# A change to a kernel

A Trainium2 kernel in raw Bass. Each change is traced through the code before it is run; then its result is given, and at the end why.

## The inputs

The reference program's inputs, by name, type and shape:

~~~text
r_dense_t: float32 [512, 256]
ids: int32 [512, 26]
tbl_0: float32 [1000, 64]
tbl_1: float32 [125000, 64]
tbl_2: float32 [1000, 64]
tbl_3: float32 [12500, 64]
tbl_4: float32 [12500, 64]
tbl_5: float32 [12500, 64]
tbl_6: float32 [1000, 64]
tbl_7: float32 [12500, 64]
tbl_8: float32 [1000, 64]
tbl_9: float32 [1250, 64]
tbl_10: float32 [125000, 64]
tbl_11: float32 [1250, 64]
tbl_12: float32 [1250, 64]
tbl_13: float32 [1000, 64]
tbl_14: float32 [1000, 64]
tbl_15: float32 [1250, 64]
tbl_16: float32 [1000, 64]
tbl_17: float32 [1250, 64]
tbl_18: float32 [125000, 64]
tbl_19: float32 [1000, 64]
tbl_20: float32 [1250, 64]
tbl_21: float32 [1000, 64]
tbl_22: float32 [12500, 64]
tbl_23: float32 [1000, 64]
tbl_24: float32 [1000, 64]
tbl_25: float32 [1000, 64]
W_top1: float32 [768, 512]
b_top1: float32 [512]
W_top2: float32 [512, 256]
b_top2: float32 [256]
W_top3: float32 [256, 1]
L0_rec_Wd: float32 [128, 256]
L0_rec_gd: float32 [128]
L0_rec_bd: float32 [128]
L0_rec_Ws: float32 [128, 64]
L0_rec_gs: float32 [128]
L0_rec_bs: float32 [128]
L0_rec_Wsi: float32 [32, 26]
L0_rec_gsi: float32 [32]
L0_rec_bsi: float32 [32]
L0_rec_Wl: float32 [512, 528]
L0_rec_gl: float32 [512]
L0_rec_bl: float32 [512]
~~~

## The kernel

This version passes the check below. Parts that the changes do not touch are left out, as marked.

~~~python
from contextlib import ExitStack
import numpy as np
import concourse.bass as bass
from concourse import mybir
ALU = mybir.AluOpType
ACT = mybir.ActivationFunctionType
AX = mybir.AxisListType
F32 = mybir.dt.float32
I32 = mybir.dt.int32
P = 128
VOCAB = [1000, 125000, 1000, 12500, 12500, 12500, 1000, 12500, 1000, 1250, 125000, 1250, 1250, 1000,
         1000, 1250, 1000, 1250, 125000, 1000, 1250, 1000, 12500, 1000, 1000, 1000]
NF = len(VOCAB)
D = 64
EW = 128
PR = 32
B = 512
CHUNKS = B // P
HALF = P // 2
TILES = HALF * NF // P
QUARTERS = 4
QB = HALF // QUARTERS
SLOTS = CHUNKS * QUARTERS
SPAN = 6
MAXD = 512
USED = 384
DENSE = 256
H1 = 512
H2 = 256
BANDS = 4
BAND = PR // BANDS
MOMENTS = PR + 2
KU = USED // P
KD = DENSE // P
EPS = 1e-5
def pair_pieces():
    pieces, at = [], 0
    for band in (0, 1, 3, 2):
        pair, end = BAND * BAND * band, PR * BAND
        while pair < end:
            number = min(end - pair, P - at % P)
            pieces.append((at // P, at % P, band, pair, number))
            at, pair = at + number, pair + number
    assert at % P == 0
    return pieces
PIECES = pair_pieces()
KZ = PIECES[-1][0] + 1
MOVES = 16 * (len(PIECES) + 1)
def first_sample(t):
    return P * t // NF
def tiles_of(q):
    end = [-(-(q1 + 1) * QB * NF // P) for q1 in range(QUARTERS)]
    begin = end[q - 1] if q else 0
    return begin, end[q] - begin
def mix_parts(q):
    parts = []
    for t in range(TILES):
        lo = max(q * QB, first_sample(t))
        hi = min((q + 1) * QB, (P * (t + 1) - 1) // NF + 1)
        if lo < hi:
            parts.append((t, lo - first_sample(t), lo - q * QB, hi - lo))
    return parts
PACK = {}
# ... lines 64 to 67 left out
PACKED = max(end for _, end in PACK.values())
PAIR_PACK = {}
# ... lines 70 to 73 left out
PAIR_COLUMNS = max(end for _, end in PAIR_PACK.values())
def tower(nc, table, ids, offs, small, row_w, owner, dense_t, wd_t, pairs, wl, w1, w2, z_dram, s_dram, out):
    with ExitStack() as ctx:
        def sb(name, shape, dt=F32):
            return ctx.enter_context(nc.sbuf_tensor(name, shape, dt))
        def psum(name, shape):
            return ctx.enter_context(nc.psum_tensor(name, shape, F32))
        def sem(name):
            return ctx.enter_context(nc.semaphore(name))
        turn_ps = psum("turn_ps", [P, 512])
        quad_ps = psum("quad_ps", [P, 512])
        mix_ps = psum("mix_ps", [P, 512])
# ... lines 86 to 89 left out
        dense_ps = [o_ps[:], o_turn_ps[:], dots_ps[:], mix_ps[:]]
        bl_ps = o_turn_ps
        xsum_ps = proj_ps[:, 1, :]
        moment_ps = o_ps[0:MOMENTS, :]
        o_last_ps = turn_ps
        h1_ps = [quad_ps[:], mix_ps[:], proj_ps[:, 0, :], proj_ps[:, 1, :]]
        h2_ps = [o_ps[:], dots_ps[:]]
        h2_last_ps = o_turn_ps
        y_ps = turn_ps[:, 0:CHUNKS]
        ids_sb = sb("ids_sb", [P, CHUNKS * TILES * 2], I32)
        offs_sb = sb("offs_sb", [P, CHUNKS * TILES * 2], I32)
        rows_sb = sb("rows_sb", [P, CHUNKS * TILES * 2], I32)
        e_rows = sb("e_rows", [P, TILES, 2 * D])
        e_unit = sb("e_unit", [P, TILES, 2 * D])
        e_cols = sb("e_cols", [P, 2, 4 * P])
        e_prod = sb("e_prod", [P, 4 * 2, D])
        var_n = sb("var_n", [P, 8])
        std_n = sb("std_n", [P, 8])
        rstd_n = sb("rstd_n", [P, 8])
        f_sb = sb("f_sb", [P, 2, 2, 512])
        y_sq = sb("y_sq", [P, 2 * QB, PR])
        var_p = sb("var_p", [P, 2 * QB])
        std_p = sb("std_p", [P, 2 * QB])
        rstd_p = sb("rstd_p", [P, 2 * QB])
        feats = sb("feats", [P, 2, 2 * QB, PR + 2])
# ... lines 115 to 120 left out
        small_sb = sb("small_sb", [P, PACKED])
        eye_sb, ws_sb, wsi_sb, gs_sb, gd_sb, bd_sb, gl_sb, bl_sb, b1_sb, b2_sb, w3_sb = (
            small_sb[:, begin:end] for begin, end in PACK.values())
        pairs_sb = sb("pairs_sb", [P, PAIR_COLUMNS])
# ... lines 125 to 163 left out
        o_var = sb("o_var", [P, 1])
        o_std = sb("o_std", [P, 1])
        o_rstd = sb("o_rstd", [P, 1])
        o_unit = sb("o_unit", [P, USED])
        o_sb = sb("o_sb", [P, KU, B])
        h1_dense = sb("h1_dense", [P, H1 // P, B])
        h1_sb = sb("h1_sb", [P, H1 // P, B])
        h2_sb = sb("h2_sb", [P, H2 // P, B])
        y_out = sb("y_out", [P, CHUNKS])
        ids_in, small_in, mixw_in, dense_in = sem("ids_in"), sem("small_in"), sem("mixw_in"), sem("dense_in")
        w1_in, wl_in, w2_in, out_done = sem("w1_in"), sem("wl_in"), sem("w2_in"), sem("out_done")
        pairs_in, w1_dense_in = sem("pairs_in"), sem("w1_dense_in")
        gathered = [sem(f"gathered{q}") for q in range(QUARTERS)]
        rows_ready = sem("rows_ready")
        consts = sem("consts")
        prep_dve, prep_pe, prep_act = sem("prep_dve"), sem("prep_pe"), sem("prep_act")
        turned, cols_ready, quad_done, var_ready, std_ready, unit_ready = (
            sem(n) for n in ("turned", "cols_ready", "quad_done", "var_ready", "std_ready", "unit_ready"))
        mixed, f_ready, projected, sq_ready, ssq_ready, stdp_ready = (
            sem(n) for n in ("mixed", "f_ready", "projected", "sq_ready", "ssq_ready", "stdp_ready"))
        y_ready, x_placed, dotted, z_saved, z_moved, z_last_moved = (
            sem(n) for n in ("y_ready", "x_placed", "dotted", "z_saved", "z_moved", "z_last_moved"))
        chain = sem("chain")
        prod_done, rstdn_done, rstdp_done = (sem(n) for n in ("prod_done", "rstdn_done", "rstdp_done"))
        xsum_done, xsum_saved, pick_ready, moment_done, moment_saved, moment_ready = (
            sem(n) for n in ("xsum_done", "xsum_saved", "pick_ready", "moment_done", "moment_saved", "moment_ready"))
        o_done, osq_done, ovar_done, ostd_done, orstd_done, o_scaled, o_turned, o_saved, x_ready, moments_ready = (
            sem(n) for n in ("o_done", "osq_done", "ovar_done", "ostd_done", "orstd_done", "o_scaled", "o_turned",
                             "o_saved", "x_ready", "moments_ready"))
        wl_summed, z_out = sem("wl_summed"), sem("z_out")
        bl_done, b1_ready, dense_done, dense_saved, wl_mean_ready, wl_ready, w1_ready, h1_summed = (
            sem(n) for n in ("bl_done", "b1_ready", "dense_done", "dense_saved", "wl_mean_ready", "wl_ready",
                             "w1_ready", "h1_summed"))
        h1_done, h1_ready, h2_done, h2_ready, top_done, y_done = (
            sem(n) for n in ("h1_done", "h1_ready", "h2_done", "h2_ready", "top_done", "y_done"))
        block = ctx.enter_context(nc.Block())
        def slots(eng, stages, extra=()):
            latest = max(late for late, _ in stages)
            def slot(chunk, q, s=None):
                for late, stage in stages:
                    if s is None or 0 <= s - late < SLOTS:
                        stage(chunk + (q - late) // QUARTERS, (q - late) % QUARTERS)
                for after, work in extra:
                    if s == after:
                        work()
            peeled = -(-latest // QUARTERS) * QUARTERS
            for s in range(peeled):
                slot(s // QUARTERS, s % QUARTERS, s)
            with eng.Fori(peeled // QUARTERS, CHUNKS) as chunk:
                for q in range(QUARTERS):
                    slot(chunk, q)
            for s in range(SLOTS, SLOTS + latest):
                slot(s // QUARTERS, s % QUARTERS, s)
        def wait(eng, semaphore, count):
            if not isinstance(count, int) or count > 0:
                eng.wait_ge(semaphore, count)
        def with_last(stage):
            def of_chunk(chunk, q):
                if q == QUARTERS - 1:
                    stage(chunk)
            return of_chunk
        def is_last(chunk):
            return isinstance(chunk, int) and chunk == CHUNKS - 1
        def in_loop(stage):
            return with_last(lambda chunk: None if isinstance(chunk, int) else stage(chunk))
        @block.sync
        def _(sp):
            sp.dma_start(ids_sb[:], ids).then_inc(ids_in, 16)
            sp.dma_start(offs_sb[:], offs).then_inc(ids_in, 16)
            sp.dma_start(small_sb[:], small).then_inc(small_in, 16)
            sp.dma_start(wd_sb[:], wd_t).then_inc(dense_in, 16)
            sp.dma_start(dense_sb[:], dense_t).then_inc(dense_in, 16)
            sp.dma_start(w1_sb[:, KU:KU + KD, :], w1[:, KU:KU + KD, :]).then_inc(w1_dense_in, 16)
            sp.dma_start(row_w_sb[:], row_w).then_inc(mixw_in, 16)
            sp.dma_start(owner_sb[:], owner).then_inc(mixw_in, 16)
            sp.dma_start(pairs_sb[:], pairs).then_inc(pairs_in, 16)
            sp.wait_ge(gathered[0], 32 * tiles_of(0)[1])
            sp.dma_start(w1_sb[:, 0:KU, :], w1[:, 0:KU, :]).then_inc(w1_in, 16)
            for q in range(1, QUARTERS):
                sp.wait_ge(gathered[q], 32 * tiles_of(q)[1])
                begin, end = (q - 1) * KZ // 3, q * KZ // 3
                sp.dma_start(wl_sb[:, begin:end, :], wl[:, begin:end, :]).then_inc(wl_in, 16)
            sp.dma_start(w2_sb[:], w2).then_inc(w2_in, 16)
            def write_z(chunk):
                sp.wait_ge(z_saved, chunk * QUARTERS + QUARTERS)
                mine = z_mine[:, bass.ds(chunk, 1), :, :]
                sp.dma_start(z_dram[bass.ds(chunk, 1), :, :, :].rearrange("s b p n -> p (s b) n"),
                             mine[:, :, 1:PR + 1, :].rearrange("p s (b c) g -> p (s b) (c g)", b=BANDS)).then_inc(z_out, 16)
                sp.dma_start(s_dram[bass.ds(chunk, 1), :, :].rearrange("s p g -> p (s g)"),
                             mine[:, :, 0, :].rearrange("p s g -> p (s g)")).then_inc(z_out, 16)
                sp.wait_ge(z_out, chunk * 32 + 32)
            def read_z(chunk, pairs_on_rows, semaphore):
                for t, row, band, pair, number in PIECES:
                    sp.dma_start(pairs_on_rows[row:row + number, t, :, :],
                                 z_dram[bass.ds(chunk, 1), band, :, :].rearrange(
                                     "s (k p) (c g) -> (s p c) k g", k=4, g=PR)[pair:pair + number, :, :]
                                 ).then_inc(semaphore, 16)
                sp.dma_start(moments[0:PR, bass.ds(chunk, 1), :, :].rearrange("p s k g -> p (s k) g"),
                             s_dram[bass.ds(chunk, 1), :, :].rearrange("s (k p) g -> p (s k) g", k=4)
                             ).then_inc(semaphore, 16)
            write_z(0)
            read_z(0, z_pairs, z_moved)
            with sp.Fori(1, CHUNKS - 1) as chunk:
                write_z(chunk)
                sp.wait_ge(o_done, chunk)
                sp.wait_ge(moments_ready, chunk)
                read_z(chunk, z_pairs, z_moved)
            write_z(CHUNKS - 1)
            read_z(CHUNKS - 1, z_last, z_last_moved)
            sp.wait_ge(y_done, 1)
            sp.dma_start(out, y_out[:]).then_inc(out_done, 16)
            sp.wait_ge(out_done, 16)
        @block.gpsimd
        def _(pool):
            pool.memset(ones[:], 1.0).then_inc(consts, 1)
            pool.memset(eps[:], EPS).then_inc(consts, 1)
            pool.memset(gram[:], 0.0).then_inc(consts, 1)
            pool.memset(proj_w[:], 0.0).then_inc(consts, 1)
            pool.memset(feats[:, :, :, 0], 1.0).then_inc(consts, 1)
            pool.wait_ge(rows_ready, 1)
            for chunk in range(CHUNKS):
                for q in range(QUARTERS):
                    wait(pool, unit_ready, QUARTERS * (chunk - 1) + q + 1)
                    t0, nt = tiles_of(q)
                    for t in range(t0, t0 + nt):
                        for ab in range(2):
                            col = (chunk * TILES + t) * 2 + ab
                            pool.indirect_dma_start(
                                out=e_rows[:, t, D * ab:D * (ab + 1)], out_offset=None, in_=table,
                                in_offset=bass.IndirectOffsetOnAxis(ap=rows_sb[:, col:col + 1], axis=0),
                            ).then_inc(gathered[q], 16)
        @block.tensor
        def _(pe):
            pe.wait_ge(small_in, 16)
            pe.wait_ge(consts, 5)
            pe.wait_ge(prep_dve, 2)
            pe.matmul(quad_ps[:, 0:PR], ones[0:NF, :], wsi_c[:], start=True, stop=True).then_inc(prep_pe, 1)
            pe.transpose(turn_ps[:, 0:D], ws_c[:], eye_sb[0:D, 0:D]).then_inc(prep_pe, 1)
            pe.wait_ge(prep_act, 2)
            pe.matmul(mix_ps[:, 0:D], ws_rows[:].rearrange("p a d -> p (a d)"), ws_rows[:, 0, :], start=True,
                      stop=True).then_inc(prep_pe, 1)
            pe.wait_ge(prep_act, 3)
            pe.transpose(dots_ps[0:D, 0:EW], ws_grows[:], eye_sb).then_inc(prep_pe, 1)
            pe.wait_ge(dense_in, 32)
            pe.wait_ge(prep_dve, 3)
            for j in range(KD):
                mm = pe.matmul(proj_ps[:, 0, :], wd_c[:, j, :], dense_sb[:, j, :], start=(j == 0), stop=(j == KD - 1))
            mm.then_inc(prep_pe, 1)
            def top_dense(j):
                for c in range(KD):
                    mm = pe.matmul(dense_ps[j], w1_sb[:, KU + c, P * j:P * (j + 1)], dense_sb[:, c, :],
                                   start=(c == 0), stop=(c == KD - 1))
                mm.then_inc(dense_done, 1)
            pe.wait_ge(w1_dense_in, 16)
            top_dense(0)
# ... lines 319 to 322 left out
            def sum_x():
                pe.wait_ge(x_ready, 1)
                pe.matmul(xsum_ps, ones[:], x_sb[:], start=True, stop=True).then_inc(xsum_done, 1)
                pe.wait_ge(dense_saved, H1 // P)
            def top_bl():
                pe.wait_ge(w1_in, 16)
                for j in range(H1 // P):
                    for c in range(KU):
                        mm = pe.matmul(bl_ps[:, j:j + 1], w1_sb[:, c, P * j:P * (j + 1)], bl_sb[:, c:c + 1],
                                       start=(c == 0), stop=(c == KU - 1))
                mm.then_inc(bl_done, 1)
                pe.wait_ge(xsum_saved, 1)
            def weigh_moments(first, number):
                pe.wait_ge(wl_in, 16 * 3)
                pe.wait_ge(pick_ready, 1)
                for c in range(first, first + number):
                    mm = pe.matmul(moment_ps, pick[:, c, :], wl_sb[:, c, :], start=(c == 0), stop=(c == KZ - 1))
                if first + number == KZ:
                    mm.then_inc(moment_done, 1)
            def turn(chunk, q):
                t0, nt = tiles_of(q)
                s = chunk * QUARTERS + q
                pe.wait_ge(gathered[q], chunk * (32 * nt) + 32 * nt)
                wait(pe, cols_ready, s)
                for t in range(nt):
                    mm = pe.transpose(turn_ps[:, P * t:P * (t + 1)], e_rows[:, t0 + t, :], eye_sb)
                mm.then_inc(turned, 1)
            def mix(chunk, q):
                s = chunk * QUARTERS + q
                pe.wait_ge(unit_ready, s + 1)
                wait(pe, f_ready, 2 * s)
                for n, (t, lo, at, number) in enumerate(mix_parts(q)):
                    mm = pe.matmul(mix_ps[:, PR * at:PR * (at + number)], e_unit[:, t, :],
                                   mixw_sb[:, t, lo:lo + number, :].rearrange("k b p -> k (b p)"),
                                   start=(n == 0), stop=(n == len(mix_parts(q)) - 1), skip_group_check=True)
                mm.then_inc(mixed, 1)
            def quad(chunk, q):
                _, nt = tiles_of(q)
                s = chunk * QUARTERS + q
                pe.wait_ge(cols_ready, s + 1)
                wait(pe, var_ready, s)
                for t in range(nt):
                    mm = pe.matmul(quad_ps[:, P * t:P * (t + 1)], e_cols[:, q % 2, P * t:P * (t + 1)], gram[:],
                                   start=True, stop=True)
                mm.then_inc(quad_done, 1)
            def dots(chunk, q):
                s = chunk * QUARTERS + q
                pe.wait_ge(y_ready, 2 * s + 2)
                pe.wait_ge(x_placed, s + 1)
                wait(pe, z_saved, s)
                for g in range(2 * QB // 4):
                    for k in range(4):
                        f = feats[:, q % 2, 4 * g + k, :]
                        mm = pe.matmul(dots_ps[PR * k:PR * (k + 1), (PR + 1) * g:(PR + 1) * (g + 1)], f[:, 2:PR + 2],
                                       f[:, 0:PR + 1], start=True, stop=True)
                mm.then_inc(dotted, 1)
            def project(chunk, q):
                s = chunk * QUARTERS + q
                for ab in range(2):
                    wait(pe, y_ready, 2 * s - 1 + ab)
                    pe.wait_ge(f_ready, 2 * s + ab + 1)
                    pe.matmul(proj_ps[:, ab, :], proj_w[:], f_sb[:, q % 2, ab, :], start=True,
                              stop=True).then_inc(projected, 1)
                if isinstance(s, int) and s == SLOTS - 2:
                    top_1_early()
            def linear(chunk, part=range(KZ + 1)):
                pe.wait_ge(wl_ready, KZ)
                pe.wait_ge(moment_ready, 1)
                if is_last(chunk):
                    pairs_on_rows, moments_on_rows, bank = z_last, moment_last, o_last_ps
                    pe.wait_ge(z_last_moved, MOVES)
                    pe.wait_ge(cols_ready, SLOTS)
                else:
                    pairs_on_rows, moments_on_rows, bank = z_pairs, moment_cols, o_ps
                    pe.wait_ge(z_moved, chunk * MOVES + MOVES)
                    wait(pe, o_scaled, chunk)
                for c in part:
                    if c < KZ:
                        pe.matmul(bank[:], pairs_on_rows[:, c, :, :].rearrange("p k g -> p (k g)"), wl_sb[:, c, :],
                                  start=(c == 0), stop=False)
                    else:
                        pe.wait_ge(moments_ready, chunk + 1)
                        pe.matmul(bank[:], moments_on_rows[:], moment_w[:], start=False, stop=True).then_inc(o_done, 1)
            def turn_o(chunk):
                pe.wait_ge(o_scaled, chunk + 1)
                wait(pe, o_saved, chunk)
                for j in range(KU):
                    mm = pe.transpose(o_turn_ps[:, P * j:P * (j + 1)], o_unit[:, P * j:P * (j + 1)], eye_sb)
                mm.then_inc(o_turned, 1)
            def top_1(j, first, number):
                for c in range(KU):
                    mm = pe.matmul(h1_ps[j][:, P * first:P * (first + number)], w1_g[:, c, P * j:P * (j + 1)],
                                   o_sb[:, c, P * first:P * (first + number)], start=(c == 0), stop=(c == KU - 1))
                return mm
            def top_1_early():
                pe.wait_ge(w1_ready, 1)
                pe.wait_ge(o_saved, CHUNKS - 2)
                pe.wait_ge(var_ready, SLOTS)
                top_1(0, 0, CHUNKS - 2)
            slots(pe, [(3, project), (1, quad), (0, turn), (2, mix), (4, dots), (8, in_loop(turn_o)), (7, in_loop(linear))],
                  extra=[(1, sum_x), (1, top_bl), (3, lambda: weigh_moments(0, 3)),
                         (4, lambda: weigh_moments(3, KZ - 3)), (SLOTS + 2, lambda: linear(CHUNKS - 2, range(0, 3)))])
            pe.wait_ge(w1_ready, 1)
            pe.wait_ge(w2_in, 16)
            pe.wait_ge(o_saved, CHUNKS - 2)
            linear(CHUNKS - 2, range(3, KZ + 1))
            for j in range(1, H1 // P - 1):
                top_1(j, 0, CHUNKS - 2)
            turn_o(CHUNKS - 2)
            top_1(H1 // P - 1, 0, CHUNKS - 2)
            pe.wait_ge(o_saved, CHUNKS - 1)
            for j in range(H1 // P):
                top_1(j, CHUNKS - 2, 1).then_inc(h1_done, 1)
            linear(CHUNKS - 1)
            def top_2(first, number, turn, part=range(H1 // P)):
                for c in part:
                    pe.wait_ge(h1_ready, H1 // P * turn + c + 1)
                    for j in range(H2 // P):
                        to = (h2_last_ps[:, P * j:P * (j + 1)] if turn else h2_ps[j][:, P * first:P * (first + number)])
                        mm = pe.matmul(to, w2_sb[:, c, P * j:P * (j + 1)],
                                       h1_sb[:, c, P * first:P * (first + number)],
                                       start=(c == 0 and not (turn and j)),
                                       stop=(c == H1 // P - 1), skip_group_check=True)
                        if c == H1 // P - 1:
                            mm.then_inc(h2_done, 1)
            def top_3(first, number, turn):
                pe.wait_ge(h2_ready, H2 // P * (turn + 1))
                for chunk in range(first, first + number):
                    for c in range(H2 // P):
                        mm = pe.matmul(y_ps[:, chunk:chunk + 1], h2_sb[:, c, P * chunk:P * (chunk + 1)], w3_sb[:, c:c + 1],
                                       start=(c == 0), stop=(c == H2 // P - 1))
                return mm
            pe.wait_ge(z_saved, SLOTS)
            top_2(0, CHUNKS - 1, 0, range(0, 2))
            turn_o(CHUNKS - 1)
# ... lines 458 to 466 left out
        def _(act):
# ... lines 468 to 476 left out
            act.wait_ge(prep_pe, 2)
            act.copy(ws_rows[:], turn_ps[:, 0:D].unsqueeze(1).to_broadcast([P, 2, D])).then_inc(prep_act, 1)
            act.activation(ws_grows[:], turn_ps[:, 0:D], ACT.Copy, scale=gs_sb[:, 0:1]).then_inc(prep_act, 1)
            act.wait_ge(prep_pe, 3)
            act.copy(gram[0:D, 0:D], mix_ps[0:D, 0:D])
# ... lines 482 to 489 left out
            for j in range(H1 // P):
                act.wait_ge(dense_done, j + 1)
                act.copy(h1_dense[:, j, :], dense_ps[j]).then_inc(dense_saved, 1)
            def square(chunk, q):
                s = chunk * QUARTERS + q
                wait(act, ssq_ready, s)
                for ab in range(2):
                    act.wait_ge(projected, 2 * s + ab + 1)
                    act.activation(y_sq[:, QB * ab:QB * (ab + 1), :].rearrange("p b q -> p (b q)"),
                                   proj_ps[:, ab, :], ACT.Square).then_inc(sq_ready, 1)
            def save_cols(chunk, q):
                _, nt = tiles_of(q)
                s = chunk * QUARTERS + q
                act.wait_ge(turned, s + 1)
                wait(act, quad_done, s - 1)
                act.copy(e_cols[:, q % 2, 0:P * nt], turn_ps[:, 0:P * nt]).then_inc(cols_ready, 1)
            def save_f(chunk, q):
                s = chunk * QUARTERS + q
                act.wait_ge(mixed, s + 1)
                wait(act, projected, 2 * s - 2)
                for ab in range(2):
                    act.copy(f_sb[0:D, q % 2, ab, :], mix_ps[D * ab:D * (ab + 1), :]).then_inc(f_ready, 1)
            def root_n(chunk, q):
                s = chunk * QUARTERS + q
                act.wait_ge(var_ready, s + 1)
                act.activation(std_n[:], var_n[:], ACT.Sqrt, bias=eps[:, 0:1], scale=1.0 / EW).then_inc(std_ready, 1)
            def root_p(chunk, q):
                s = chunk * QUARTERS + q
                act.wait_ge(ssq_ready, s + 1)
                act.activation(std_p[:], var_p[:], ACT.Sqrt, bias=eps[:, 0:1], scale=1.0 / PR).then_inc(stdp_ready, 1)
            def place_x(chunk, q):
                s = chunk * QUARTERS + q
                act.wait_ge(x_ready, 1)
                wait(act, dotted, s - 1)
                x = x_sb[:].rearrange("p (s k q a i) -> p s k q a i", s=CHUNKS, k=4, q=QUARTERS, a=2)
                for ab in range(2):
                    src = x[:, bass.ds(chunk, 1), :, q, ab, :].rearrange("p s k i -> p (s i) k")
                    last = act.copy(feats[:, q % 2, QB * ab:QB * (ab + 1), 1].rearrange("p (i k) -> p i k", k=4), src)
                last.then_inc(x_placed, 1)
            def save_z(chunk, q):
                s = chunk * QUARTERS + q
                act.wait_ge(dotted, s + 1)
                n = 2 * QB // 4
                act.copy(z_mine[:, bass.ds(chunk, 1), :, n * q:n * (q + 1)].rearrange("p s c g -> p (s c) g"),
                         dots_ps[:, 0:(PR + 1) * n].rearrange("p (g c) -> p c g", c=PR + 1)).then_inc(z_saved, 1)
            def save_xsum():
                act.wait_ge(xsum_done, 1)
                act.copy(moments[PR:PR + 1, :, :, :].rearrange("p s k g -> p (s k g)"),
                         xsum_ps[PR:PR + 1, :]).then_inc(xsum_saved, 1)
            def save_moment_w():
                act.wait_ge(moment_done, 1)
                act.activation(moment_w[:], moment_ps, ACT.Copy, scale=gsi_m[0:MOMENTS, :]).then_inc(moment_saved, 1)
            def gain_wl(first, number):
                act.wait_ge(wl_mean_ready, 1)
                act.wait_ge(moment_done, 1)
                for c in range(first, first + number):
                    act.activation(wl_sb[:, c, :], wl_sb[:, c, :], ACT.Identity, bias=wl_bias[:, c:c + 1],
                                   scale=wl_gain[:, c:c + 1]).then_inc(wl_ready, 1)
            def gain_w1():
                act.wait_ge(w1_in, 16)
                for c in range(KU):
                    last = act.activation(w1_g[:, c, :], w1_sb[:, c, :], ACT.Copy, scale=gl_sb[:, c:c + 1])
                last.then_inc(w1_ready, 1)
            def take_moments(chunk):
                if is_last(chunk):
                    act.wait_ge(z_last_moved, MOVES)
                else:
                    act.wait_ge(z_moved, chunk * MOVES + MOVES)
                    wait(act, o_done, chunk)
                act.copy((moment_last if is_last(chunk) else moment_cols)[:],
                         moments[:, bass.ds(chunk, 1), :, :].rearrange("p s k g -> p (s k g)")
                         ).then_inc(moments_ready, 1)
            def square_o(chunk):
                act.wait_ge(o_done, chunk + 1)
                act.activation(o_sq[:], (o_last_ps if is_last(chunk) else o_ps)[:], ACT.Square).then_inc(osq_done, 1)
            def root_o(chunk):
                act.wait_ge(ovar_done, chunk + 1)
                act.activation(o_std[:], o_var[:], ACT.Sqrt, bias=eps[:, 0:1], scale=1.0 / MAXD).then_inc(ostd_done, 1)
            def scale_o(chunk):
                act.wait_ge(orstd_done, chunk + 1)
                act.activation(o_unit[:], (o_last_ps if is_last(chunk) else o_ps)[:, 0:USED], ACT.Copy, scale=o_rstd[:, 0:1]).then_inc(o_scaled, 1)
            def save_o(chunk):
                act.wait_ge(o_turned, chunk + 1)
                act.copy(o_sb[:, :, :].rearrange("p j (s b) -> p j s b", b=P)[:, :, bass.ds(chunk, 1), :],
                         o_turn_ps[:, 0:USED].rearrange("p (j s b) -> p j s b", s=1, b=P)).then_inc(o_saved, 1)
            slots(act, [(8, in_loop(square_o)), (2, root_n), (3, square), (3, root_p), (8, in_loop(root_o)),
                        (8, in_loop(scale_o)), (0, save_cols), (3, place_x), (2, save_f), (4, save_z), (8, in_loop(save_o)),
                        (6, with_last(lambda chunk: None if is_last(chunk) else take_moments(chunk)))],
                  extra=[(1, save_xsum), (2, gain_w1), (5, save_moment_w), (5, lambda: gain_wl(0, 1)),
                         (6, lambda: gain_wl(1, 2)), (7, lambda: gain_wl(3, KZ - 3))])
            def relu_1(first, number, turn):
                for j in range(H1 // P):
                    act.wait_ge(h1_summed, H1 // P * turn + j + 1)
                    at = slice(P * first, P * (first + number))
                    act.activation(h1_sb[:, j, at], h1_dense[:, j, at], ACT.Relu,
                                   bias=b1_all[:, j:j + 1]).then_inc(h1_ready, 1)
            def relu_2(first, number, turn):
                for j in range(H2 // P):
                    act.wait_ge(h2_done, H2 // P * 2 if turn else j + 1)
                    at = slice(P * first, P * (first + number))
                    act.activation(h2_sb[:, j, at], h2_last_ps[:, P * j:P * (j + 1)] if turn else h2_ps[j][:, at], ACT.Relu, bias=b2_sb[:, j:j + 1]).then_inc(h2_ready, 1)
            square_o(CHUNKS - 2)
            root_o(CHUNKS - 2)
            scale_o(CHUNKS - 2)
            save_o(CHUNKS - 2)
# ... lines 595 to 606 left out
        def _(dve):
            links = [0]
            def link(instruction):
                links[0] += 1
                instruction.then_inc(chain, 1)
                dve.wait_ge(chain, links[0])
            def centre(out, in_, mean, width):
                link(dve.tensor_reduce(mean, in_, AX.X, ALU.add))
                link(dve.tensor_scalar(mean, mean, 1.0 / width, None, ALU.mult))
                return dve.tensor_tensor(out, in_, mean.unsqueeze(2).to_broadcast(list(in_.shape)), ALU.subtract)
# ... lines 617 to 628 left out
            dve.tensor_tensor(mixw_sb[:], row_w_sb[:].unsqueeze(2).to_broadcast(wide),
                              owner_sb[:].unsqueeze(3).to_broadcast(wide), ALU.mult).then_inc(prep_dve, 1)
            dve.wait_ge(prep_act, 7)
            link(dve.reciprocal(x_rstd[:], x_std[:]))
            link(dve.tensor_tensor(x_unit[:], proj_ps[:, 0, :], x_rstd[:], ALU.mult))
            dve.tensor_scalar(x_sb[:], x_unit[:], gd_sb[:, 0:1], bd_sb[:, 0:1], ALU.mult, ALU.add).then_inc(x_ready, 1)
            def variance_p(chunk, q):
                s = chunk * QUARTERS + q
                wait(dve, stdp_ready, s)
                for ab in range(2):
                    dve.wait_ge(sq_ready, 2 * s + ab + 1)
                    last = dve.tensor_reduce(var_p[:, QB * ab:QB * (ab + 1)], y_sq[:, QB * ab:QB * (ab + 1), :], AX.X,
                                             ALU.add)
                last.then_inc(ssq_ready, 1)
            def variance_n(chunk, q):
                t0, nt = tiles_of(q)
                s = chunk * QUARTERS + q
                dve.wait_ge(quad_done, s + 1)
                wait(dve, std_ready, s)
                dve.wait_ge(gathered[q], chunk * (32 * nt) + 32 * nt)
                dve.tensor_tensor(e_prod[:, 0:2 * nt, :].rearrange("p a d -> p (a d)"), quad_ps[:, 0:P * nt],
                                  e_rows[:, t0:t0 + nt, :].rearrange("p t d -> p (t d)"), ALU.mult).then_inc(prod_done, 1)
                dve.wait_ge(prod_done, s + 1)
                dve.tensor_reduce(var_n[:, 0:2 * nt], e_prod[:, 0:2 * nt, :], AX.X, ALU.add).then_inc(var_ready, 1)
            def norm_p(chunk, q):
                s = chunk * QUARTERS + q
                wide = [P, QB, PR]
                dve.wait_ge(stdp_ready, s + 1)
                dve.reciprocal(rstd_p[:], std_p[:]).then_inc(rstdp_done, 1)
                dve.wait_ge(rstdp_done, s + 1)
                wait(dve, dotted, s - 1)
                for ab in range(2):
                    dve.tensor_tensor(feats[:, q % 2, QB * ab:QB * (ab + 1), 2:PR + 2],
                                      proj_ps[:, ab, :].rearrange("p (b q) -> p b q", q=PR),
                                      rstd_p[:, QB * ab:QB * (ab + 1)].unsqueeze(2).to_broadcast(wide),
                                      ALU.mult).then_inc(y_ready, 1)
            def norm_n(chunk, q):
                t0, nt = tiles_of(q)
                s = chunk * QUARTERS + q
                dve.wait_ge(std_ready, s + 1)
                dve.reciprocal(rstd_n[:], std_n[:]).then_inc(rstdn_done, 1)
                dve.wait_ge(rstdn_done, s + 1)
                wait(dve, mixed, s - QUARTERS + 1 + (q < QUARTERS - 1))
                dve.tensor_tensor(e_unit[:, t0:t0 + nt, :].rearrange("p t (a d) -> p (t a) d", d=D),
                                  e_rows[:, t0:t0 + nt, :].rearrange("p t (a d) -> p (t a) d", d=D),
                                  rstd_n[:, 0:2 * nt].unsqueeze(2).to_broadcast([P, 2 * nt, D]),
                                  ALU.mult).then_inc(unit_ready, 1)
            def sum_b1():
                dve.wait_ge(bl_done, 1)
                dve.tensor_tensor(b1_all[:], bl_ps[:, 0:H1 // P], b1_sb, ALU.add).then_inc(b1_ready, 1)
            def mean_wl(first, number):
                dve.wait_ge(wl_in, 16 * 3)
                dve.tensor_reduce(wl_mean[:, first:first + number], wl_sb[:, first:first + number, :], AX.X,
                                  ALU.add).then_inc(wl_summed, 1)
                if first + number == KZ:
                    dve.wait_ge(wl_summed, 2)
                    link(dve.tensor_scalar(wl_mean[:], wl_mean[:], -1.0 / MAXD, None, ALU.mult))
                    dve.tensor_tensor(wl_bias[:], wl_mean[:], wl_gain[:], ALU.mult).then_inc(wl_mean_ready, 1)
            def choose_moments():
                dve.wait_ge(pairs_in, 16)
                shape = [P, KZ, MOMENTS]
                link(dve.tensor_tensor(pick_p[:], is_p.rearrange("p (k m) -> p k m", m=MOMENTS),
                                       bsi_c.unsqueeze(2).to_broadcast(shape), ALU.mult))
                link(dve.tensor_tensor(pick_c[:], is_c.rearrange("p (k m) -> p k m", m=MOMENTS),
                                       bsi_p.unsqueeze(2).to_broadcast(shape), ALU.mult))
                link(dve.tensor_tensor(pick[:], pick_p[:], pick_c[:], ALU.add))
                link(dve.tensor_tensor(one_w[:], bsi_p, bsi_c, ALU.mult))
                dve.tensor_scalar(pick[:, :, MOMENTS - 1], one_w[:], float(EW), None, ALU.mult).then_inc(pick_ready, 1)
                link(dve.tensor_tensor(wl_gain[:], gsi_p, gsi_c, ALU.mult))
            def centre_moment_w():
                dve.wait_ge(moment_saved, 1)
                link(dve.tensor_reduce(moment_mean[:], moment_w[:], AX.X, ALU.add))
                link(dve.tensor_scalar(moment_mean[:], moment_mean[:], 1.0 / MAXD, None, ALU.mult))
                dve.tensor_scalar(moment_w[:], moment_w[:], moment_mean[:, 0:1], None,
                                  ALU.subtract).then_inc(moment_ready, 1)
            def variance_o(chunk):
                dve.wait_ge(osq_done, chunk + 1)
                dve.tensor_reduce(o_var[:], o_sq[:], AX.X, ALU.add).then_inc(ovar_done, 1)
            def invert_o(chunk):
                dve.wait_ge(ostd_done, chunk + 1)
                dve.reciprocal(o_rstd[:], o_std[:]).then_inc(orstd_done, 1)
            slots(dve, [(2, norm_n), (8, in_loop(variance_o)), (3, variance_p), (8, in_loop(invert_o)), (3, norm_p),
                        (1, variance_n)],
                  extra=[(1, choose_moments), (1, sum_b1), (3, lambda: mean_wl(0, 3)), (4, lambda: mean_wl(3, KZ - 3)),
                         (5, centre_moment_w)])
            def add_dense(first, number, turn):
                for j in range(H1 // P):
                    dve.wait_ge(h1_done, H1 // P * turn + j + 1)
                    at = slice(P * first, P * (first + number))
                    dve.tensor_tensor(h1_dense[:, j, at], h1_ps[j][:, at], h1_dense[:, j, at],
                                      ALU.add).then_inc(h1_summed, 1)
            variance_o(CHUNKS - 2)
            invert_o(CHUNKS - 2)
            add_dense(0, CHUNKS - 1, 0)
            variance_o(CHUNKS - 1)
            invert_o(CHUNKS - 1)
            add_dense(CHUNKS - 1, 1, 1)
def kernel(**inputs):
    import concourse.bacc as bacc
    from concourse.bass_utils import run_bass_kernel_spmd
    a = {k: np.asarray(v) for k, v in inputs.items()}
    def by_partition(m):
        return np.ascontiguousarray(m.reshape(-1, P, m.shape[1]).transpose(1, 0, 2))
    def columns(v):
        return np.ascontiguousarray(v.reshape(-1, P).T)
    order = np.arange(B).reshape(CHUNKS, 2, QUARTERS, QB // 4, 4).transpose(0, 4, 2, 1, 3).reshape(-1)
    small = np.zeros((P, PACKED), np.float32)
    def put(name, v):
        begin, end = PACK[name]
        small[:v.shape[0], begin:end] = v
# ... lines 739 to 790 left out
    args = [nc.dram_tensor(f"{name}_dram", v.shape, mybir.dt.from_np(v.dtype), kind="ExternalInput").ap()
            for name, v in arrays.items()]
    args.append(nc.dram_tensor("z_dram", (CHUNKS, BANDS, P, BAND * PR), F32).ap())
    args.append(nc.dram_tensor("s_dram", (CHUNKS, P, PR), F32).ap())
    args.append(nc.dram_tensor("out_dram", (P, CHUNKS), F32, kind="ExternalOutput").ap())
# ... lines 796 to 801 left out
~~~

## The check

Each version is built for the chip and then run in the instruction-level simulator with its race detector on. The run must end, and the outputs must be finite and agree with the reference within bounds. A version can fail by a data race, a semaphore race, a deadlock, NaN or inf, wrong values, a read of memory that it has not written, or a refusal by the build. The simulator fills memory that was never written with NaN and refuses most reads of bytes that still belong to an earlier tile. The race detector takes semaphore waits and drains, with what follows from them, as order. Queue order serves between TensorE's matmuls and transposes, except in the row-tile case below; on another engine it does not order a compute instruction's write after an earlier compute instruction's read, whatever the distance. It also counts as data races, when nothing orders them, two engines on one PSUM bank and 32-partition quadrant, reads included; two matmuls from different row tiles of one tiling mode into one bank and quadrant; and two Pool instructions in which different Q7 cores both read or both write the same 16 partitions, the cores being counted from each operand's start partition. A wait on an engine's compute instruction covers its earlier compute instructions. Most reads of SBUF or PSUM bytes last written under another tensor's name are refused, padding included.

## Change 1, to the kernel above

~~~diff
--- before.py
+++ after.py
@@ -99,7 +99,7 @@
         ids_sb = sb("ids_sb", [P, CHUNKS * TILES * 2], I32)
         offs_sb = sb("offs_sb", [P, CHUNKS * TILES * 2], I32)
         rows_sb = sb("rows_sb", [P, CHUNKS * TILES * 2], I32)
-        e_rows = sb("e_rows", [P, TILES, 2 * D])
+        e_rows = sb("e_rows", [P, CHUNKS, TILES, 2 * D])
         e_unit = sb("e_unit", [P, TILES, 2 * D])
         e_cols = sb("e_cols", [P, 2, 4 * P])
         e_prod = sb("e_prod", [P, 4 * 2, D])
@@ -197,22 +197,16 @@
         h1_done, h1_ready, h2_done, h2_ready, top_done, y_done = (
             sem(n) for n in ("h1_done", "h1_ready", "h2_done", "h2_ready", "top_done", "y_done"))
         block = ctx.enter_context(nc.Block())
-        def slots(eng, stages, extra=()):
+        def slots(stages, extra=()):
             latest = max(late for late, _ in stages)
-            def slot(chunk, q, s=None):
+            def slot(chunk, q, s):
                 for late, stage in stages:
-                    if s is None or 0 <= s - late < SLOTS:
+                    if 0 <= s - late < SLOTS:
                         stage(chunk + (q - late) // QUARTERS, (q - late) % QUARTERS)
                 for after, work in extra:
                     if s == after:
                         work()
-            peeled = -(-latest // QUARTERS) * QUARTERS
-            for s in range(peeled):
-                slot(s // QUARTERS, s % QUARTERS, s)
-            with eng.Fori(peeled // QUARTERS, CHUNKS) as chunk:
-                for q in range(QUARTERS):
-                    slot(chunk, q)
-            for s in range(SLOTS, SLOTS + latest):
+            for s in range(SLOTS + latest):
                 slot(s // QUARTERS, s % QUARTERS, s)
         def wait(eng, semaphore, count):
             if not isinstance(count, int) or count > 0:
@@ -225,7 +219,7 @@
         def is_last(chunk):
             return isinstance(chunk, int) and chunk == CHUNKS - 1
         def in_loop(stage):
-            return with_last(lambda chunk: None if isinstance(chunk, int) else stage(chunk))
+            return with_last(lambda chunk: stage(chunk) if chunk < CHUNKS - 2 else None)
         @block.sync
         def _(sp):
             sp.dma_start(ids_sb[:], ids).then_inc(ids_in, 16)
@@ -283,13 +277,12 @@
             pool.wait_ge(rows_ready, 1)
             for chunk in range(CHUNKS):
                 for q in range(QUARTERS):
-                    wait(pool, unit_ready, QUARTERS * (chunk - 1) + q + 1)
                     t0, nt = tiles_of(q)
                     for t in range(t0, t0 + nt):
                         for ab in range(2):
                             col = (chunk * TILES + t) * 2 + ab
                             pool.indirect_dma_start(
-                                out=e_rows[:, t, D * ab:D * (ab + 1)], out_offset=None, in_=table,
+                                out=e_rows[:, chunk, t, D * ab:D * (ab + 1)], out_offset=None, in_=table,
                                 in_offset=bass.IndirectOffsetOnAxis(ap=rows_sb[:, col:col + 1], axis=0),
                             ).then_inc(gathered[q], 16)
         @block.tensor
@@ -345,7 +338,7 @@
                 pe.wait_ge(gathered[q], chunk * (32 * nt) + 32 * nt)
                 wait(pe, cols_ready, s)
                 for t in range(nt):
-                    mm = pe.transpose(turn_ps[:, P * t:P * (t + 1)], e_rows[:, t0 + t, :], eye_sb)
+                    mm = pe.transpose(turn_ps[:, P * t:P * (t + 1)], e_rows[:, chunk, t0 + t, :], eye_sb)
                 mm.then_inc(turned, 1)
             def mix(chunk, q):
                 s = chunk * QUARTERS + q
@@ -419,7 +412,7 @@
                 pe.wait_ge(o_saved, CHUNKS - 2)
                 pe.wait_ge(var_ready, SLOTS)
                 top_1(0, 0, CHUNKS - 2)
-            slots(pe, [(3, project), (1, quad), (0, turn), (2, mix), (4, dots), (8, in_loop(turn_o)), (7, in_loop(linear))],
+            slots([(3, project), (1, quad), (0, turn), (2, mix), (4, dots), (8, in_loop(turn_o)), (7, in_loop(linear))],
                   extra=[(1, sum_x), (1, top_bl), (3, lambda: weigh_moments(0, 3)),
                          (4, lambda: weigh_moments(3, KZ - 3)), (SLOTS + 2, lambda: linear(CHUNKS - 2, range(0, 3)))])
             pe.wait_ge(w1_ready, 1)
@@ -572,7 +565,7 @@
                 act.wait_ge(o_turned, chunk + 1)
                 act.copy(o_sb[:, :, :].rearrange("p j (s b) -> p j s b", b=P)[:, :, bass.ds(chunk, 1), :],
                          o_turn_ps[:, 0:USED].rearrange("p (j s b) -> p j s b", s=1, b=P)).then_inc(o_saved, 1)
-            slots(act, [(8, in_loop(square_o)), (2, root_n), (3, square), (3, root_p), (8, in_loop(root_o)),
+            slots([(8, in_loop(square_o)), (2, root_n), (3, square), (3, root_p), (8, in_loop(root_o)),
                         (8, in_loop(scale_o)), (0, save_cols), (3, place_x), (2, save_f), (4, save_z), (8, in_loop(save_o)),
                         (6, with_last(lambda chunk: None if is_last(chunk) else take_moments(chunk)))],
                   extra=[(1, save_xsum), (2, gain_w1), (5, save_moment_w), (5, lambda: gain_wl(0, 1)),
@@ -647,7 +640,7 @@
                 wait(dve, std_ready, s)
                 dve.wait_ge(gathered[q], chunk * (32 * nt) + 32 * nt)
                 dve.tensor_tensor(e_prod[:, 0:2 * nt, :].rearrange("p a d -> p (a d)"), quad_ps[:, 0:P * nt],
-                                  e_rows[:, t0:t0 + nt, :].rearrange("p t d -> p (t d)"), ALU.mult).then_inc(prod_done, 1)
+                                  e_rows[:, chunk, t0:t0 + nt, :].rearrange("p t d -> p (t d)"), ALU.mult).then_inc(prod_done, 1)
                 dve.wait_ge(prod_done, s + 1)
                 dve.tensor_reduce(var_n[:, 0:2 * nt], e_prod[:, 0:2 * nt, :], AX.X, ALU.add).then_inc(var_ready, 1)
             def norm_p(chunk, q):
@@ -670,7 +663,7 @@
                 dve.wait_ge(rstdn_done, s + 1)
                 wait(dve, mixed, s - QUARTERS + 1 + (q < QUARTERS - 1))
                 dve.tensor_tensor(e_unit[:, t0:t0 + nt, :].rearrange("p t (a d) -> p (t a) d", d=D),
-                                  e_rows[:, t0:t0 + nt, :].rearrange("p t (a d) -> p (t a) d", d=D),
+                                  e_rows[:, chunk, t0:t0 + nt, :].rearrange("p t (a d) -> p (t a) d", d=D),
                                   rstd_n[:, 0:2 * nt].unsqueeze(2).to_broadcast([P, 2 * nt, D]),
                                   ALU.mult).then_inc(unit_ready, 1)
             def sum_b1():
@@ -707,7 +700,7 @@
             def invert_o(chunk):
                 dve.wait_ge(ostd_done, chunk + 1)
                 dve.reciprocal(o_rstd[:], o_std[:]).then_inc(orstd_done, 1)
-            slots(dve, [(2, norm_n), (8, in_loop(variance_o)), (3, variance_p), (8, in_loop(invert_o)), (3, norm_p),
+            slots([(2, norm_n), (8, in_loop(variance_o)), (3, variance_p), (8, in_loop(invert_o)), (3, norm_p),
                         (1, variance_n)],
                   extra=[(1, choose_moments), (1, sum_b1), (3, lambda: mean_wl(0, 3)), (4, lambda: mean_wl(3, KZ - 3)),
                          (5, centre_moment_w)])
~~~

### Trace

1. Hunks in order.
- `e_rows` gains a chunk axis: [P, 4, 13, 128] fp32.
- `slots` loses `eng` and the `Fori`; slots 0 to SLOTS + latest − 1 are unrolled with integer `chunk`.
- `in_loop` now runs its stage when `chunk < CHUNKS - 2`.
- Pool: `wait(pool, unit_ready, ...)` is removed; gathers write `e_rows[:, chunk, t, ...]` and still increment `gathered[q]` by 16.
- `turn`: reads `e_rows[:, chunk, t0 + t, :]`.
- The `slots` calls on PE and ACT drop the engine argument.
- `variance_n` and `norm_n`: read `e_rows[:, chunk, t0:t0 + nt, :]`.
- The `slots` call on DVE drops the engine argument.

2. Constants. NF = 26, HALF = 64, TILES = 64·26/128 = 13, QB = 16, SLOTS = 16. In `tiles_of`, `end` = ceil(416/128), ceil(832/128), ceil(1248/128), ceil(1664/128) = 4, 7, 10, 13. The quarters are (0,4), (4,3), (7,3), (10,3). Quarter 0 has 8 gathers per chunk, adding 128 to `gathered[0]`; the others have 6 gathers, adding 96. These match `32 * nt`.

3. Space. `e_rows` goes from 13·128·4 = 6656 bytes per partition to 26624, a growth of 19968 bytes. The allocations in lines 115 to 120 and 125 to 163 are left out, so no total can be formed.

4. Does the unrolled `slots` emit the same sequence? All three calls have latest = 8. Before: peeled = 8, slots 0 to 7 as integers, `Fori(2, 4)` covering slots 8 to 15, then slots 16 to 23. After: slots 0 to 23. In the old loop every stage ran unconditionally; now the guard `0 <= s - late < 16` applies, and for s in 8..15 with late at most 8, s − late lies in 0..15, so it always holds. The extras sit at s = 1 to 7 and 18; none lies in 8..15, so none is newly triggered.

5. Does `in_loop` select the same calls? A late-8 stage with quarter 3 needs (s − 8) % 4 = 3: s = 11 (chunk 0), 15 (chunk 1), 19 (chunk 2), 23 (chunk 3). Before, only 11 and 15 had a register chunk; now chunks 0 and 1 pass `chunk < 2`. For late 7 (`linear`): s = 10, 14, 18, 22 give chunks 0 to 3, and again 0 and 1 run. `take_moments` (late 6) falls at s = 9, 13, 17, 21, with chunk 3 skipped by `is_last`, as before. The selections agree.

6. Do integer values change `is_last`, `wait` or the `isinstance` test in `project`? `is_last` is called only with the chunks of step 5; chunk 3 never reached it inside the old loop. `wait` now drops counts of 0, such as `wait(pe, o_scaled, 0)` and `wait(act, o_done, 0)`, which any semaphore value meets. `project` tests `s == SLOTS - 2`; its s = 14 occurs at slot 17, outside the old loop, so `top_1_early` still runs once. `bass.ds(chunk, 1)` already took integers in the peeled `save_z` and `place_x`. The instruction order per engine is unchanged.

7. New reads of `e_rows`. The transposes read SBUF [128, 128] at `e_rows[:, chunk, t0 + t, :]`; the DVE reads are contiguous [128, nt, 128] slices, so the `rearrange` merges hold. Every (chunk, t, ab) region is written by exactly one gather under the name `e_rows`: 4·13·2 = 104 gathers. No region is written twice, so the write-after-read hazard that the removed wait covered is gone. Index use is consistent between writer and readers.

8. What else went with the removed wait? It held chunk c's gathers for quarter q until `unit_ready` reached 4(c − 1) + q + 1, that is until `norm_n` of chunk c − 1, quarter q had finished. That `norm_n` follows `variance_n` on DVE, which contains `dve.wait_ge(gathered[q], chunk * (32 * nt) + 32 * nt)`, and follows `turn` through `turned`, `cols_ready` and `quad_done`. So in the old code no chunk-c increment of `gathered[q]` could occur before PE's and DVE's waits for chunk c − 1 had been met. The count 128 on `gathered[0]` meant exactly the 8 gathers of chunk 0.

9. The Pool stream now. After `pool.wait_ge(rows_ready, 1)` it issues all 104 gathers with no wait. On `gathered[0]`: 8 gathers of chunk 0, then 18 gathers on the other semaphores, then 8 gathers of chunk 1 (up to 256), chunk 2 (384), chunk 3 (512). Nothing places chunk 1's issue after chunk 0's completion.

10. The waiters on that semaphore. `sp.wait_ge(gathered[0], 32 * tiles_of(0)[1])` waits for 128; `turn(0, 0)` waits for 128; `variance_n(0, 0)` waits for 128. Can 128 be reached by increments other than chunk 0's eight? The Trainium skill, "DMA: Bandwidth & Descriptors", states that each of up to 16 engines adds its own +1, that nothing orders DMAs across the 16 engines, and that with two DMAs in flight on one semaphore the later one's early completions can fill the count while the earlier has not landed. If one engine lags on a chunk-0 gather while the others proceed into chunk 1's gathers, 128 is met with chunk-0 rows missing. The 18 gathers in between are issue distance, not a semaphore wait. The wait can therefore be met by different sets of increments.

11. The other quarters and trips. `gathered[1]` at 96 (chunk 0), 192 (chunk 1) and 288 (chunk 2) has the same ambiguity against the next chunk's six gathers, as do quarters 2 and 3. Only chunk 3's waits, 512 and 384, are the full totals and are unambiguous.

12. Is there another line that orders chunk 1's gathers? Pool has no other wait in the loop, and `rows_ready` is met once before any gather. Splitting the buffer separates the bytes but the four semaphores are still shared by all chunks. Nothing printed closes the gap.

13. Consequence for data. If the wait at 128 gives no order from chunk 0's gathers, the transpose in `turn(0, 0)` reading `e_rows[:, 0, 0, :]` is unordered against its writer. That read comes after the ambiguous wait, on PE and likewise on DVE, so it is downstream of the semaphore fault.

14. Deadlock. Removing a Pool wait removes a dependency only; totals on every semaphore are unchanged, so all waits remain reachable.

15. Weighing. The unrolling and `in_loop` rewrite reproduce the old order, and the new indices are legal and written before use by name. The space total is unknown. The fault that stands on the printed lines is the wait for 128 on `gathered[0]`, and its siblings, against unordered increments from later chunks; it is present on every schedule, since the missing order is structural, and it is met at the first gathers. A data race on `e_rows` ranks second as its consequence. The forecast is a semaphore race.

Verdict before the run: it fails with a semaphore race (chance of passing: 10 in 100).

### Result

The version failed with a semaphore race.

~~~text
SemaphoreRace: Pool (I-257) increments semaphore 110:gathered0 from 128 to 144 and is not ordered after SP (I-62)'s wait for it >= 128, which can be met by Pool (I-179) (incremented it to 16), Pool (I-182) (incremented it to 32), Pool (I-185) (incremented it to 48), Pool (I-188) (incremented it to 64), Pool (I-191) (incremented it to 80), Pool (I-194) (incremented it to 96), Pool (I-197) (incremented it to 112), Pool (I-200) (incremented it to 128) and also by Pool (I-182) (incremented it to 32), Pool (I-185) (incremented it to 48), Pool (I-188) (incremented it to 64), Pool (I-191) (incremented it to 80), Pool (I-194) (incremented it to 96), Pool (I-197) (incremented it to 112), Pool (I-200) (incremented it to 128) and this update: on hardware the wait may pass after either.
~~~

## Trying a fix

Steps 9 to 11 found this fault: Pool (I-257) is the ninth gather on `gathered0`, raising it from 128 to 144, and SP (I-62) is the wait for 128. A repair needs one semaphore per chunk and quarter; restoring the Pool wait would undo the change.

~~~diff
--- before.py
+++ after.py
@@ -174,5 +174,5 @@
         w1_in, wl_in, w2_in, out_done = sem("w1_in"), sem("wl_in"), sem("w2_in"), sem("out_done")
         pairs_in, w1_dense_in = sem("pairs_in"), sem("w1_dense_in")
-        gathered = [sem(f"gathered{q}") for q in range(QUARTERS)]
+        gathered = [sem(f"gathered{s}") for s in range(SLOTS)]
         rows_ready = sem("rows_ready")
         consts = sem("consts")
@@ -285,5 +285,5 @@
                                 out=e_rows[:, chunk, t, D * ab:D * (ab + 1)], out_offset=None, in_=table,
                                 in_offset=bass.IndirectOffsetOnAxis(ap=rows_sb[:, col:col + 1], axis=0),
-                            ).then_inc(gathered[q], 16)
+                            ).then_inc(gathered[chunk * QUARTERS + q], 16)
         @block.tensor
         def _(pe):
@@ -336,5 +336,5 @@
                 t0, nt = tiles_of(q)
                 s = chunk * QUARTERS + q
-                pe.wait_ge(gathered[q], chunk * (32 * nt) + 32 * nt)
+                pe.wait_ge(gathered[s], 32 * nt)
                 wait(pe, cols_ready, s)
                 for t in range(nt):
@@ -639,5 +639,5 @@
                 dve.wait_ge(quad_done, s + 1)
                 wait(dve, std_ready, s)
-                dve.wait_ge(gathered[q], chunk * (32 * nt) + 32 * nt)
+                dve.wait_ge(gathered[s], 32 * nt)
                 dve.tensor_tensor(e_prod[:, 0:2 * nt, :].rearrange("p a d -> p (a d)"), quad_ps[:, 0:P * nt],
                                   e_rows[:, chunk, t0:t0 + nt, :].rearrange("p t d -> p (t d)"), ALU.mult).then_inc(prod_done, 1)
~~~

Each of the 16 semaphores now gets only its own slot's gathers, 128 or 96 in all, and every wait asks for that full total. SP's indices 0 to 3 still name chunk 0's quarters, so its lines stand. Twelve more semaphores are taken; `gathered0` is number 110 and about 60 are declared after it, so 256 should suffice. What remains is a left-out use of `gathered` or an order on Pool that the removed wait supplied unseen; both look unlikely. Chance of passing: 89 in 100.

The patched version passed the check.

The run confirms that a semaphore per slot cures the fault; the patched version was not run on a chip. It keeps the unrolling and the unthrottled gathers and costs twelve more semaphores. "A repair needs one semaphore per chunk and quarter" is too strong: a Pool wait for the previous chunk's full count on `gathered[q]` would also supply order. The four hunks were tested only together.

## Why change 1 failed

The check's rule: a wait for at least a count is safe from an increment ordered after the wait, or after the increments that the wait counted; with neither, it is a race when the wait can also be met with that increment in place of a counted one, as here. Before the change, the removed wait gave the second order: it held the next chunk's gathers until `norm_n`, which follows `variance_n`'s wait for the same count on DVE. That covered SP's wait as well.

A chip would be exposed too (not run). The Trainium skill, "DMA: Bandwidth & Descriptors", says a later DMA's early engine completions can fill a shared count before an earlier DMA has landed. SP's wait only paces weight loads, but `turn` and `variance_n` use the same count before reading `e_rows`.

The trace in hindsight. The forecast was right, and by the real cause. Step 10 decided it, naming SP's wait for 128 and the 18 gathers that give distance but no order; step 9 supplied the unguarded issue. Step 8 covered only PE's and DVE's waits in the old code and left SP's wait unexamined. Step 3 rested on left-out lines; the patched version keeps the larger `e_rows` and passes, so space suffices. Steps 4 to 6 are borne out, as the patched version keeps the unrolling. The second fault of step 13, unordered reads of `e_rows`, is absent there: `turn` and `variance_n` wait for each slot's full count.

To carry over. When a buffer is split per chunk so that a producer's back-pressure wait can be dropped, check whether the DMA completion semaphore is still shared across chunks: a wait below its final total can then be met by later DMAs' increments, unless these are ordered after that wait or after the increments that it counted.
